# A change to a kernel

A Trainium2 kernel in raw Bass. Each change is traced through the code before it is run; then its result is given, and at the end why.

## The inputs

From the reference program:

~~~python
kernel_name = 'mk_recurrent_d2_jaxref_r4_5af280'
~~~

The reference program's inputs, by name, type and shape:

~~~text
L0_attn_x: float32 [2, 2048, 256]
L0_attn_W_Q: float32 [256, 256]
L0_attn_W_K: float32 [256, 256]
L0_attn_W_V: float32 [256, 256]
L0_attn_W_o: float32 [256, 256]
L0_ffn_centroids: float32 [8, 256]
L0_ffn_ln_g: float32 [8, 256]
L0_ffn_ln_b: float32 [8, 256]
L0_ffn_w1: float32 [8, 1024, 256]
L0_ffn_b1: float32 [8, 1024]
L0_ffn_w2: float32 [8, 256, 1024]
L0_ffn_b2: float32 [8, 256]
L1_attn_Wqkv: float32 [256, 768]
L1_attn_bqkv: float32 [768]
L1_attn_Wproj: float32 [256, 256]
L1_attn_bproj: float32 [256]
L1_ffn_norm_weight: float32 [256]
L1_ffn_gate_weight: bfloat16 [8, 256]
L1_ffn_gate_bias: bfloat16 [8]
L1_ffn_mlp1_weight: bfloat16 [8, 512, 256]
L1_ffn_mlp1_bias: bfloat16 [8, 512]
L1_ffn_mlp2_weight: bfloat16 [8, 256, 256]
L1_ffn_mlp2_bias: bfloat16 [8, 256]
~~~

## The kernel

This version passes the check below. Parts that the changes do not touch are left out, as marked.

~~~python
from contextlib import ExitStack
import numpy as np
import concourse.bass as bass
from concourse import mybir
F32 = mybir.dt.float32
BF16 = mybir.dt.bfloat16
I32 = mybir.dt.int32
U32 = mybir.dt.uint32
ALU = mybir.AluOpType
ACT = mybir.ActivationFunctionType
AX = mybir.AxisListType
P = 128
D = 256
KD = D // P
H = 16
DH = D // H
HG = 4
NG = H // HG
GW = HG * DH
S = 2048
NB = 2
TS = S // P
NT = NB * TS
NU = NG * NB
NE = 8
# ... lines 26 to 30 left out
CH = 512
CT = CH // P
NC = S // CH
NPART = 6
KR = NPART * DH
MR = 2
BIG = -1.0e30
C_ID, C_UP, C_MQ, C_ONE, C_K128, C_SLOT, C_PICK = 0, 128, 256, 384, 512, 576, 656
# ... lines 39 to 50 left out
def rotary_tables():
    inv = np.float32(1.0) / np.float32(10000.0) ** (np.arange(0, DH, 2, dtype=np.float32) / np.float32(DH))
    f = np.arange(S, dtype=np.float32)[:, None] * inv[None, :].astype(np.float32)
    row = np.arange(P) % DH
    lay = lambda a: a.astype(np.float32).T[row // 2]
    return lay(np.cos(f)), lay(np.sin(f)) * np.where(row % 2, 1, -1).astype(np.float32)[:, None]
class Core:
    def __init__(self, nc, stack):
        self.nc, self.stack, self.held = nc, stack, []
    def sb(self, name, shape, dt=F32, stack=None):
        return (stack or self.stack).enter_context(self.nc.sbuf_tensor(name, shape, dt))
    def ps(self, name, cols, dt=F32, stack=None):
        return (stack or self.stack).enter_context(self.nc.psum_tensor(name, [P, cols], dt))
    def sem(self, name):
        return self.stack.enter_context(self.nc.semaphore(name))
    def phase_sem(self, name):
        self.held.append(self.nc.alloc_semaphore(name))
        return self.held[-1]
    def end_phase(self):
        self.nc.clear_and_free_semaphores(self.held)
        self.held = []
        self.nc.all_engine_barrier()
    def dram(self, name, shape, dt=F32):
        return self.nc.dram_tensor(name, shape, dt).ap()
def bc(ap, axis, n):
    ap = ap.unsqueeze(axis)
    shape = list(ap.shape)
    shape[axis] = n
    return ap.to_broadcast(shape)
def load_constants(core, T):
# ... lines 81 to 87 stand in the diff
    zero_done = core.sem("zero_done")
    with nc.Block() as block:
        @block.sync
        def _(sp):
            sp.dma_start(T.cst[:, :], T.cst_dram).then_inc(cst_in, 16)
        @block.gpsimd
        def _(pool):
            pool.memset(T.zero[:, :], 0.0).then_inc(zero_done, 1)
        @block.vector
# ... lines 97 to 104 stand in the diff
    dve.tensor_tensor(var, bs[:, :, 2], bs[:, :, 5], ALU.add).then_inc(merged, 1)
    dve.wait_ge(merged, 6 * call + 3)
    dve.tensor_scalar(mean, mean, 0.5, None, ALU.mult).then_inc(merged, 1)
    dve.tensor_tensor(dif, dif, dif, ALU.mult).then_inc(merged, 1)
    dve.tensor_scalar(var, var, 1.0 / D, EPS, ALU.mult, ALU.add).then_inc(merged, 1)
    dve.wait_ge(merged, 6 * call + 6)
    return dve.scalar_tensor_tensor(var, dif, 0.25, var, ALU.mult, ALU.add)
def norm_project(core, T, L, x_dram, w_dram, X):
    nc = core.nc
# ... lines 114 to 116 left out
    with ExitStack() as st:
        sb = lambda n, s, d=F32: core.sb(f"a{L}_{n}", s, d, st)
        ps = lambda n, c, d=F32: core.ps(f"a{L}_{n}", c, d, st)
        sem = lambda n: core.phase_sem(f"a{L}_{n}")
        w = sb("w", [P, KD, 3 * D])
        bs = [sb(f"bs{k}", [P, NT, 6]) for k in range(2)]
# ... lines 123 to 127 left out
        xT = [sb(f"xT{u}", [P, KD, CH]) for u in range(2)]
        rest_ = [sb(f"rest{u}", [P, CH]) for u in range(2)]
        sp_ = [sb(f"sp{i}", [P, 3, CH], BF16) for i in range(NSP)]
        vs = [sb(f"vs{u}", [P, NG, 2, GW]) for u in range(2)]
        psT = [ps(f"psT{k}", CH) for k in range(KD)]
        NQ = 2 if L else 4
        NV = 2 if L else 1
# ... lines 135 to 148 left out
        hi = sem("hi")
# ... lines 150 to 172 left out
        else:
            cent = sb("cent", [P, KD, NE])
            psC = ps("psC", CH)
            scored = sem("scored")
            aff_left = sem("aff_left")
        tiles = lambda c: range(CT * c, CT * c + CT)
# ... lines 179 to 181 left out
        with nc.Block() as block:
            @block.sync
            def _(sp):
                def load_x(c):
                    sp.dma_start(X[:, CT * c:CT * c + CT, :], xd[:, CT * c:CT * c + CT, :]).then_inc(x_in[c], 16)
# ... lines 187 to 200 left out
                def store_parts(c, blk):
                    n = NBLK * c + blk
                    sp.wait_ge(low, n + 1)
                    dst = T.qk_dram[batch(c)][blk // KD][
# ... lines 205 to 230 left out
            def _(dve):
                calls = [0]
                def statistics(k, c):
# ... lines 234 to 237 left out
                    for t in tiles(c):
                        dve.bn_stats(bs[k][:, t, :], X[:, t, :]).then_inc(stat, 1)
# ... lines 240 to 243 left out
                def normalise(k, c):
                    dve.wait_ge(std_ok[k], c + 1)
                    dve.reciprocal(cols(rstd[k], c), cols(std[k], c)).then_inc(rstd_ok[k], 1)
# ... lines 247 to 276 left out
                def leave_v(c, half):
# ... lines 278 to 281 left out
                    dst = vs[n % 2][:, :, :, :].rearrange("p g t c -> p t g c")
                    src = psV[n % NV][:, :].rearrange("p (t g c) -> p t g c", t=2, g=NG)
# ... lines 284 to 328 left out
            def _(pool):
# ... lines 330 to 333 left out
                for c in range(NCK):
# ... lines 335 to 344 left out
                    if L == 0:
# ... lines 346 to 349 left out
                        lo, end = (SLOT0 + 2) * c // NE, (SLOT0 + 2) * (c + 1) // NE
# ... lines 351 to 355 left out
            def _(act):
# ... lines 357 to 374 left out
                def middle(c, blk):
# ... lines 376 to 473 left out
def scores_of_layer1(core, T):
# ... lines 475 to 477 left out
    with ExitStack() as st:
        sb = lambda n, s, d=F32: core.sb(f"r_{n}", s, d, st)
        ps = lambda n, c, d=F32: core.ps(f"r_{n}", c, d, st)
        sem = lambda n: core.phase_sem(f"r_{n}")
# ... lines 482 to 498 left out
        scored = sem("scored")
# ... lines 500 to 558 left out
def route(core, T, L):
    nc = core.nc
    NCH = L + 1
    NV = NCH * NT
    NS = (SLOT1 if L else SLOT0) + 2
    with ExitStack() as st:
        sb = lambda n, s, d=F32: core.sb(f"t{L}_{n}", s, d, st)
        ps = lambda n, c, d=F32: core.ps(f"t{L}_{n}", c, d, st)
        sem = lambda n: core.phase_sem(f"t{L}_{n}")
# ... lines 568 to 577 left out
        base = sb("base", [P, NE])
        past = sb("past", [P, NS, NE])
        eidf = sb("eidf", [P, NS])
        where = sb("where", [P, NV, NE])
# ... lines 582 to 584 left out
        psS = ps("psS", 512)
        step = sem("step")
# ... lines 587 to 593 left out
        slot = T.cst[:, C_SLOT:C_SLOT + NS]
# ... lines 595 to 678 left out
    rows = T.nf[:, v % NT, :] if L else T.X[:, v, :]
# ... lines 680 to 682 left out
def experts0(core, T):
    nc = core.nc
    with ExitStack() as st:
        sb = lambda n, s, d=F32: core.sb(f"e0_{n}", s, d, st)
        ps = lambda n, c, d=F32: core.ps(f"e0_{n}", c, d, st)
        sem = lambda n: core.phase_sem(f"e0_{n}")
# ... lines 689 to 718 left out
        NS = SLOT0
        with nc.Block() as block:
# ... lines 721 to 766 left out
            def _(act):
# ... lines 768 to 770 left out
                def affine(u, s):
# ... lines 772 to 774 left out
                    for k in range(KD):
                        a = act.activation(xT[u][:, k, :], psT[:, k * P:k * P + P], ACT.Identity,
                                           scale=gbf[:, bass.ds(e * 4 + k, 1)],
# ... lines 778 to 837 left out
def experts1(core, T):
    nc = core.nc
    with ExitStack() as st:
        sb = lambda n, s, d=F32: core.sb(f"e1_{n}", s, d, st)
        ps = lambda n, c, d=F32: core.ps(f"e1_{n}", c, d, st)
        sem = lambda n: core.phase_sem(f"e1_{n}")
        W = 2 * F1
        NPT = 3
# ... lines 846 to 851 left out
        row = sb("row", [P, P], BF16)
# ... lines 853 to 861 left out
        parts = [sb(f"parts{u}", [P, NPT, 2, F1], BF16) for u in range(2)]
        aT = sb("aT", [P, 2, NPT * F1], BF16)
        y = [sb(f"y{u}", [P, 2, D]) for u in range(2)]
        psX = [ps(f"psX{u}", 1024, BF16) for u in range(2)]
# ... lines 866 to 879 left out
        step = sem("step")
# ... lines 881 to 898 left out
        with nc.Block() as block:
# ... lines 900 to 927 left out
            def _(dve):
                dve.sem_inc(clipped, 1)
                pair = psP[:, :].rearrange("p (s f) -> p s f", s=2)
# ... lines 931 to 948 left out
            def _(act):
# ... lines 950 to 984 left out
                def body(n, u):
# ... lines 986 to 998 left out
            def _(pe):
# ... lines 1000 to 1037 left out
                def layer2(n, u):
# ... lines 1039 to 1041 left out
                    for s, e in enumerate(es):
                        dst = psY[u][:, s * D:s * D + D]
# ... lines 1044 to 1056 left out
                def body(n, u):
# ... lines 1058 to 1067 left out
def combine(core, T, L, O, x_dram, w_dram, out_dram):
    nc = core.nc
    NPAIR = NT // 2
    with ExitStack() as st:
        sb = lambda n, s, d=F32: core.sb(f"c{L}_{n}", s, d, st)
        ps = lambda n, c, d=F32: core.ps(f"c{L}_{n}", c, d, st)
        sem = lambda n: core.phase_sem(f"c{L}_{n}")
# ... lines 1075 to 1090 left out
        be = sb("be", [P, NT])
        warm = sb("warm", [P, 1])
        psT = [ps(f"psT{v}", 512) for v in range(2)]
        psS = [ps(f"psS{v}", 512) for v in range(2)]
# ... lines 1095 to 1098 left out
        step = sem("step")
# ... lines 1100 to 1109 left out
        pair = lambda ap, p: ap.rearrange("(t p) d -> p t d", p=P)[:, bass.ds(2 * p, 2), :]
# ... lines 1111 to 1117 left out
        with nc.Block() as block:
            @block.sync
            def _(sp):
# ... lines 1121 to 1125 left out
                def load(p, w4):
                    sp.wait_ge(added, p + 1)
                    sp.dma_start(x[w4][:, :, :], pair(x_dram, p)).then_inc(x_in[w4], 16)
                    sp.wait_ge(mixed, p + 1)
                    sp.dma_start(xn[w4][:, :, :], pair(T.xn_dram, p)).then_inc(x_in[w4], 16)
                def body(p, w4, left):
                    v = w4 % 2
                    sp.wait_ge(added, p + RY + 1)
                    sp.dma_start(pair(out_dram, p), r[v][:, :, :]).then_inc(out[v], 16)
# ... lines 1135 to 1153 left out
            def _(dve):
                dve.sem_inc(mixed, RY)
                dve.sem_inc(biased, 2)
                dve.sem_inc(added, RY)
                NSTEP = 3 if L else 2
                def mix(p, w4):
                    v = w4 % 2
                    va, vb, hb = va2[v], vb2[v], hb2[v]
                    def then(ins, k):
                        ins.then_inc(step, 1)
                        if k:
                            dve.wait_ge(step, NSTEP * p + k)
# ... lines 1166 to 1177 left out
                    else:
# ... lines 1179 to 1189 left out
                        dve.tensor_tensor(fo[v][:, :, :], hb[:, 0], hb[:, 1], ALU.add).then_inc(mixed, 1)
                def finish(p, w4):
# ... lines 1192 to 1194 left out
                    scores = psS[v][:, :].rearrange("p (t d) -> p t d", t=2)
                    if L:
                        dve.tensor_tensor(s0[v][:, :, :], scores, bc(bias[:, :], 1, 2), ALU.add).then_inc(biased, 1)
# ... lines 1198 to 1201 left out
                    else:
                        dve.tensor_tensor(s1[v][:, :, :], scores, g[v][:, :, :], ALU.mult).then_inc(biased, 1)
                        dve.wait_ge(biased, p + 3)
                    dve.wait_ge(out[v], uses(p, v) + 16)
                    dve.tensor_tensor(r[v][:, :, :], s1[v][:, :, :], x[w4][:, :, :], ALU.add).then_inc(added, 1)
                def body(p, w4, left):
# ... lines 1208 to 1211 left out
                if L == 0:
                    dve.wait_ge(alpha_ok, 1)
                    dve.tensor_scalar(be[:, :], al[:, :], -1.0, 1.0, ALU.mult, ALU.add).then_inc(alpha_ok, 1)
# ... lines 1215 to 1220 left out
            def _(act):
                act.sem_inc(oT_ready, 2)
                act.sem_inc(gated, 2)
# ... lines 1224 to 1226 left out
                def stage(p, v):
                    act.wait_ge(turned, p + 1)
                    src = O[:, :, :, :].rearrange("p g t c -> p g (t c)")[:, :, bass.ds(p * (2 * GW), 2 * GW)]
                    act.activation(os_[v][:, :, :].rearrange("p t (g c) -> p g t c", g=NG),
                                   src.rearrange("p g (t c) -> p g t c", t=2), ACT.Copy).then_inc(staged, 1)
                def ahead(p, v):
                    act.wait_ge(turned, p + 3)
                    act.wait_ge(product, p + 1)
                    act.copy(oT[v][:, :, :].rearrange("p t d -> p (t d)"), psT[v][:, :]).then_inc(oT_ready, 1)
# ... lines 1236 to 1238 left out
                def body(p, w4, left):
# ... lines 1240 to 1247 left out
                over_pairs(act, body)
            @block.tensor
            def _(pe):
                pe.sem_inc(turned, 2)
                pe.sem_inc(product, 2)
                pe.wait_ge(w_in, 32 if L else 16)
                def turn(p, v):
                    pe.wait_ge(staged, p + 1)
                    pe.wait_ge(oT_ready, p + 1)
                    for t in range(2):
                        for k in range(KD):
                            c = (t * KD + k) * P
                            m = pe.transpose(psT[v][:, c:c + P], os_[v][:, t, k * P:k * P + P], T.idf)
                    m.then_inc(turned, 1)
                def body(p, w4, left):
                    v = w4 % 2
                    if left >= 1:
                        turn(p + 1, 1 - v)
                    pe.wait_ge(oT_ready, p + 3)
                    pe.wait_ge(biased, p + 1)
                    for t in range(2):
                        for k in range(KD):
                            m = pe.matmul(psS[v][:, t * D:t * D + D], oT[v][:, t, k * P:k * P + P], w[:, k, :],
                                          start=(k == 0), stop=(k == KD - 1))
                    m.then_inc(product, 1)
# ... lines 1273 to 1290 stand in the diff
    return CT * c * (c + 1) // 2 + j
# ... lines 1292 to 1392 stand in the diff
        taken = sem("taken")
# ... lines 1394 to 1458 stand in the diff
                        for v in todo[:4]:
                            scatter_tile(T, L, pool, v, scattered)
                        del todo[:4]
                stage(0)
                stage(1)
                if L:
                    pool.wait_ge(T.cleared[1], 16)
                else:
                    pool.dma_start(T.sorted_dram[1].rearrange("(s p) d -> p s d", p=P),
                                   bc(T.zero[:, 0:D // 2].bitcast(BF16), 1, SLOT1 + 2)).then_inc(T.cleared[1], 16)
                for m in range(NU):
# ... lines 1470 to 1528 stand in the diff
                                    pe.wait_ge(staged, m + 3)
                            a = first_col(c, j)
                            for h in range(HG):
                                x = pe.matmul(psV[32 * h:32 * h + 32, a:CH], va[par][:, j, h, :],
                                              pr[:, (HG * g + h) % NPB, a:CH],
                                              start=(j == 0), stop=(j == CT * c + CT - 1))
                            x.then_inc(valued, 1)
# ... lines 1536 to 1619 stand in the diff
    with ExitStack() as stack:
        core = Core(nc, stack)
        class T:
            pass
        T.cst_dram, T.cos_dram, T.sin_dram = ins["cst"], ins["cos"], ins["sin"]
        T.cent_dram, T.w1_dram, T.w2_dram = ins["cent"], ins["w1"], ins["w2"]
        T.gb0_dram, T.b1_dram, T.b2_dram = ins["gb0"], ins["b1"], ins["b2"]
        T.wqks_dram, T.bqk_dram, T.bv_dram = ins["wqks1"], ins["bqk"], ins["bv"]
        T.bproj_dram = ins["bproj"]
        T.nw_dram, T.gw_dram, T.gb_dram = ins["nw"], ins["gw"], ins["gb"]
        T.m1_dram, T.m2_dram, T.mb1_dram, T.mb2_dram = ins["m1"], ins["m2"], ins["mb1"], ins["mb2"]
        T.qk_dram = [[core.dram(f"qk{b}{i}", [3, D, S], BF16) for i in range(2)] for b in range(NB)]
        T.v_dram = core.dram("v", [NU, P, TS, GW])
        T.xn_dram = core.dram("xn", [NT * P, D])
        x1_dram = core.dram("x1", [NT * P, D])
        T.sorted_dram = [core.dram("sorted0", [(SLOT0 + 2) * P, D]), core.dram("sorted1", [(SLOT1 + 2) * P, D], BF16)]
        T.result_dram = [core.dram("result0", [SLOT0 * P, D]), core.dram("result1", [SLOT1 * P, D])]
        load_constants(core, T)
        T.w1_in = core.sem("w1_in")
        T.w2_in = core.sem("w2_in")
        T.cleared = [core.sem("cleared0"), core.sem("cleared1")]
        T.aff = core.sb("aff", [P, NT, NE])
        T.pos = core.sb("pos", [P, 2 * NT], U32)
        T.eid = core.sb("eid", [P, SLOT1 + 2], I32)
        T.top = core.sb("top", [P, 2, NT])
# ... lines 1645 to 1652 left out
        with ExitStack() as st:
            O = core.sb("O0", [P, NG, NT, GW], F32, st)
            attention(core, T, 0, O)
            combine(core, T, 0, O, ins["x"], ins["wo0"], x1_dram)
        with ExitStack() as st:
# ... lines 1658 to 1664 left out
            O = core.sb("O1", [P, NG, NT, GW], F32, st)
# ... lines 1666 to 1668 left out
def kernel(**inputs):
# ... lines 1670 to 1708 left out
    feed, ins = {}, {}
    for name, v in arrays.items():
        v = _np.ascontiguousarray(v)
        feed["in_" + name] = v
        ins[name] = nc.dram_tensor("in_" + name, v.shape, _mybir.dt.from_np(v.dtype), kind="ExternalInput").ap()
# ... lines 1714 to 1717 left out
~~~

## The check

Each version is built for the chip and then run in the instruction-level simulator with its race detector on. The run must end, and the outputs must be finite and agree with the reference within bounds. A version can fail by a data race, a semaphore race, a deadlock, NaN or inf, wrong values, a read of memory that it has not written, or a refusal by the build. The simulator fills memory that was never written with NaN and refuses most reads of bytes that still belong to an earlier tile.

## Change 1, to the kernel above

~~~diff
--- before.py
+++ after.py
@@ -81,7 +81,8 @@
     nc = core.nc
     T.cst = core.sb("cst", [P, C_COLS])
     T.idb = core.sb("idb", [P, P], BF16)
-    T.mask = core.sb("mask", [P, CH], BF16)
+    T.half_id = core.sb("half_id", [P, 2, P], BF16)
+    T.half_mask = core.sb("half_mask", [P, 2, P], BF16)
     T.zero = core.sb("zero", [P, D])
     T.idf = T.cst[:, C_ID:C_ID + P]
     cst_in = core.sem("cst_in")
@@ -97,8 +98,11 @@
         def _(dve):
             dve.wait_ge(cst_in, 16)
             dve.tensor_copy(T.idb[:, :], T.idf)
-            dve.memset(T.mask[:, 0:CH - P], 0.0)
-            dve.tensor_copy(T.mask[:, CH - P:CH], T.cst[:, C_MQ:C_MQ + P])
+            for part in range(2):
+                rows = lambda a: slice(64 * (a ^ part), 64 * (a ^ part) + 64)
+                for a in range(2):
+                    dve.tensor_copy(T.half_id[64 * a:64 * a + 64, part, :], T.cst[rows(a), C_ID:C_ID + P])
+                    dve.tensor_copy(T.half_mask[64 * a:64 * a + 64, part, :], T.cst[rows(a), C_MQ:C_MQ + P])
 def merge_stats(dve, bs, mean, dif, var, merged, call):
     dve.tensor_tensor(mean, bs[:, :, 1], bs[:, :, 4], ALU.add).then_inc(merged, 1)
     dve.tensor_tensor(dif, bs[:, :, 1], bs[:, :, 4], ALU.subtract).then_inc(merged, 1)
@@ -1273,18 +1277,17 @@
                 turn(0, 0)
                 over_pairs(pe, body)
         core.end_phase()
-def unit_maxima():
-    return [(c, i4, h, kc) for c in range(NC) for i4 in range(CT) for h in range(HG) for kc in range(c + 1)]
-def piece_tiles(c, i4, h, kc):
-    return min(CT, CT * (c - kc) + i4 + 1)
-PIECES = unit_maxima()
+RS = 3
+RM = 2
+PAIRS = HG // 2
+NPB = 16
+AHEAD_AT = HG * 75
+PIECES = [(c, i4, p, kc) for c in range(NC) for i4 in range(CT) for p in range(PAIRS) for kc in range(c + 1)]
 NPIECE = len(PIECES)
-NSCORE = sum(CT * (c + 1) * HG for c in range(NC))
-NGROUP = NSCORE // HG
-AHEAD = [n for n in range(NPIECE) if sum(piece_tiles(*p) for p in PIECES[:n]) >= HG * 58][0]
-RING = 3
-PSTRIDE = -(-NPIECE // RING) * RING
-piece_count = lambda k: PSTRIDE - NPIECE + 1 if k == NPIECE - 1 else 1
+NGROUP = sum(CT * (c + 1) for c in range(NC))
+def piece_tiles(c, i4, p, kc):
+    return 2 * min(CT, CT * (c - kc) + i4 + 1)
+AHEAD = [n for n in range(NPIECE) if sum(piece_tiles(*p) for p in PIECES[:n]) >= AHEAD_AT][0]
 def chunk_end(c):
     return sum(p[0] <= c for p in PIECES)
 def group_number(c, j):
@@ -1292,101 +1295,114 @@
 def maxima_steps(which, lo, hi):
     out = []
     for n in range(lo, hi):
-        out.append(("max", which) + (n,) + PIECES[n])
+        out.append(("max", which) + PIECES[n])
         if n + 1 == chunk_end(PIECES[n][0]):
             out.append(("negate", which, PIECES[n][0]))
     return out
 def attention_plan(kind):
     if kind == "first":
-        return maxima_steps(1, 0, chunk_end(0)) + [("lift", 1, 0, 0), ("lift", 1, 0, 1)]
-    scores = [("score", 0, c, j, h) for c in range(NC) for j in range(CT * (c + 1)) for h in range(HG)]
-    tiles = [min(CT, CT * (s[2] + 1) - s[3]) for s in scores]
-    at = [sum(tiles[:n]) for n in range(NSCORE + 1)]
-    beside = [[] for _ in scores]
+        return maxima_steps(1, 0, chunk_end(1)) + [("lift", 1, 0), ("lift", 1, 1)]
+    halves = [(c, j) for c in range(NC) for j in range(CT * (c + 1))]
+    width = [HG * min(CT, CT * (c + 1) - j) for c, j in halves]
+    at = [sum(width[:n]) for n in range(NGROUP + 1)]
+    beside = [[] for _ in halves]
+    middle = [[] for _ in halves]
     def spread(steps, lo, hi):
-        weight = [piece_tiles(*s[3:]) if s[0] == "max" else 0 if s[0] == "negate" else 1 for s in steps]
+        weight = [piece_tiles(*s[2:]) if s[0] == "max" else 0 for s in steps]
         total, gone = sum(weight), 0
         for s, w in zip(steps, weight):
-            where = lo + (hi - lo) * gone / total
-            slot = max(n for n in range(NSCORE) if at[n] <= where)
+            where = lo + (hi - lo) * (gone + w / 2) / total
+            slot = max(n for n in range(NGROUP) if at[n] <= where)
             beside[slot].append(s)
             if s[0] == "negate":
-                beside[slot + 3].append(("lift", s[1], s[2], 0))
-                beside[slot + 5].append(("lift", s[1], s[2], 1))
+                middle[min(slot // 2 * 2 + 2 + slot % 2 * 2, NGROUP - 2)].append(("lift",) + s[1:])
             gone += w
     if kind == "head":
-        for c in range(1, NC):
-            begin = lambda c: HG * CT * c * (c + 1) // 2
-            spread(maxima_steps(0, chunk_end(c - 1), chunk_end(c)), at[begin(c - 1)], at[begin(c) - 6])
+        spread(maxima_steps(0, chunk_end(1), chunk_end(2)), 0, HG * 22)
+        spread(maxima_steps(0, chunk_end(2), NPIECE), HG * 22, HG * 60)
     else:
-        spread(maxima_steps(0, AHEAD, NPIECE), 0, HG * 70)
+        spread(maxima_steps(0, AHEAD, NPIECE), 0, HG * 60)
     if kind != "tail":
-        spread(maxima_steps(1, 0, AHEAD), HG * (79 if kind == "head" else 71), HG * 133)
-    places = [(), (3,), (1, 3), (1, 3, 3), (0, 1, 2, 3), (0, 1, 2, 3, 3), (0, 0, 1, 2, 3, 3)]
+        spread(maxima_steps(1, 0, AHEAD), HG * 60, HG * 134)
     plan = []
-    for n in range(0, NSCORE, HG):
-        _, _, c, j, _ = scores[n]
-        others = [x for b in beside[n:n + HG] for x in b]
-        place = places[len(others)] if len(others) < len(places) else \
-            [(HG + 1) * k // len(others) for k in range(len(others))]
-        for h in range(HG):
-            plan.append(scores[n + h])
-            plan += [x for x, p in zip(others, place) if p == h]
-        if j:
-            plan.append(("value", 0, c, j - 1))
-        elif c:
-            plan += [("value", 0, c - 1, CT * c - 1), ("take", 0, c - 1)]
-        elif kind != "head":
-            plan += [("value", -1, NC - 1, CT * NC - 1), ("take", -1, NC - 1)]
-        plan += [x for x, p in zip(others, place) if p == HG]
-        if j == 2 and (c or kind != "head"):
-            plan.append(("finish", 0, c - 1) if c else ("finish", -1, NC - 1))
+    for n in range(0, NGROUP, 2):
+        c, j = halves[n]
+        end = []
+        for v in range(2):
+            others = beside[n + v]
+            cut = (len(others) + 1) // 2
+            plan += [("scores", c, j + v, 0)] + others[:cut] + [("scores", c, j + v, 2)] + others[cut:]
+            if v == 0:
+                if j:
+                    last = [(0, c, j - 2)]
+                elif c:
+                    last = [(0, c - 1, CT * c - 2)]
+                else:
+                    last = [] if kind == "head" else [(-1, NC - 1, CT * NC - 2)]
+                for w, cc, jj in last:
+                    plan += [("value", w, cc, jj), ("value", w, cc, jj + 1)]
+                    if cc != c or w:
+                        end.append(("take", w, cc))
+                plan += middle[n]
+                if j == 2 and (c or kind != "head"):
+                    plan.append(("finish", 0, c - 1) if c else ("finish", -1, NC - 1))
+        plan += end
     if kind == "tail":
-        plan += [("value", 0, NC - 1, CT * NC - 1), ("take", 0, NC - 1), ("finish", 0, NC - 1)]
+        c = NC - 1
+        plan += [("value", 0, c, CT * NC - 2), ("value", 0, c, CT * NC - 1), ("take", 0, c), ("finish", 0, c)]
     return plan
 class Plan:
     def __init__(self, kind):
-        self.steps, self.bank = [], 0
-        self.last_use = {}
+        self.steps, self.score_slot = [], {}
+        ns = nm = 0
         for s in attention_plan(kind):
-            self.steps.append((s, self.bank))
-            if s[0] == "lift":
-                self.last_use["lift", s[1], s[2]] = self.bank
-            self.bank += s[0] in ("lift", "finish")
+            self.steps.append((s, nm if s[0] in ("max", "finish", "negate") else ns))
+            if s[0] == "scores":
+                for h in range(s[3], s[3] + 2):
+                    self.score_slot[s[1], s[2], h] = ns
+                    ns += 1
+            ns += s[0] == "lift"
+            nm += s[0] in ("max", "finish")
+        self.last_s, self.last_m = ns - 1, nm - 1
+        self.scores, self.maxima = -(-ns // RS) * RS, -(-nm // RM) * RM
+    def fills_s(self, slot):
+        return self.scores - self.last_s if slot == self.last_s else 1
+    def fills_m(self, slot):
+        return self.maxima - self.last_m if slot == self.last_m else 1
 def attention(core, T, L, O):
     nc = core.nc
     first, head, body, tail = (Plan(k) for k in ("first", "head", "body", "tail"))
+    plan_of = lambda m: head if m == 0 else tail if m == NU - 1 else body
+    before_s = lambda m: first.scores + (head.scores + (m - 1) * body.scores if m else 0)
     with ExitStack() as st:
         sb = lambda n, s, d=F32: core.sb(f"s{L}_{n}", s, d, st)
         ps = lambda n, c, d=F32: core.ps(f"s{L}_{n}", c, d, st)
         sem = lambda n: core.phase_sem(f"s{L}_{n}")
         raw = [sb(f"raw{u}", [P, TS, GW]) for u in range(2)]
         va = [sb(f"va{u}", [P, TS, HG, 32]) for u in range(2)]
-        qT = [sb(f"qT{u}", [P, HG, S], BF16) for u in range(2)]
-        kT = [sb(f"kT{u}", [P, HG, S], BF16) for u in range(2)]
-        NPB = 8
+        qX = [sb(f"qX{u}", [P, PAIRS, S], BF16) for u in range(2)]
+        kX = [sb(f"kX{u}", [P, PAIRS, S], BF16) for u in range(2)]
+        qY = [sb(f"qY{u}", [P, PAIRS, S], BF16) for u in range(2)]
+        kY = [sb(f"kY{u}", [P, PAIRS, S], BF16) for u in range(2)]
         pr = sb("pr", [P, NPB, CH])
-        masked = [sb(f"masked{i}", [P, CH], BF16) for i in range(2)]
         piece = sb("piece", [P, CT, HG, NC])
         nm = sb("nm", [P, CT, HG])
-        nmp = sb("nmp", [P, CT, HG, MR], BF16)
+        nmp = [sb(f"nmp{i}", [P, CT, 2, PAIRS, MR], BF16) for i in range(2)]
+        rows = [sb(f"rows{u}", [HG * MR, CH], BF16) for u in range(2)]
         osb = sb("osb", [P, CH])
         rcp = sb("rcp", [P, CT, HG])
-        psM = [ps(f"psM{i}", CH) for i in range(RING)]
-        psS = [ps(f"psS{i}", CH) for i in range(RING)]
+        psM = [ps(f"psM{i}", 2 * CH) for i in range(RM)]
+        psS = [ps(f"psS{i}", CH) for i in range(RS)]
         psV = ps("psV", CH)
-        psX = ps("psX", 512)
-        psXb = psX[:, :].bitcast(BF16)
         loaded = [sem(f"loaded{u}") for u in range(2)]
         stack_in = [sem(f"stack_in{u}") for u in range(2)]
         pad_ok = sem("pad_ok")
         staged = sem("staged")
-        bank_full = sem("bank_full")
-        bank_free = sem("bank_free")
         rowscores = sem("rowscores")
         reduced = sem("reduced")
         row_max = sem("row_max")
         max_split = sem("max_split")
+        lift_in = sem("lift_in")
         scored = sem("scored")
         exped = sem("exped")
         valued = sem("valued")
@@ -1394,65 +1410,91 @@
         rcp_ok = sem("rcp_ok")
         scattered = sem("scattered")
         cut = sem("cut")
-        held = sem("held")
         O2 = O[:, :, :, :].rearrange("p n t c -> p (n t c)")
-        QPART = (0, 0, 1, 0, 1, 2)
-        KPART = (0, 1, 0, 2, 1, 0)
-        STACK = 16 * 2 * NPART
+        MAIN = ((0, 0), (0, 1), (1, 0), (1, 1))
+        MINOR = ((0, 2), (2, 0))
+        SIDE = (slice(0, 64), slice(64, P))
+        YROWS = len(MINOR) * DH
+        SMALL = (slice(0, YROWS + MR), slice(64, 64 + YROWS + MR))
+        MAXROW = (YROWS, 64 + YROWS)
+        STACK = 16 * 2 * 2 * NPART
+        LIFT = 16 * HG
         def segments(eng, emit):
-            emit(first, -1, 1, 0, None)
-            emit(head, 0, 0, first.bank, first)
-            base = first.bank + head.bank
+            emit(first, -1, 1, 0, 0)
+            emit(head, 0, 0, first.scores, first.maxima)
+            bs, bm = first.scores + head.scores, first.maxima + head.maxima
             with eng.Fori(0, NU // 2 - 1) as i:
-                emit(body, 2 * i + 1, 1, 2 * body.bank * i + base, head)
-                emit(body, 2 * i + 2, 0, 2 * body.bank * i + base + body.bank, body)
-            emit(tail, NU - 1, 1, base + (NU - 2) * body.bank, body)
-        def lifted(plan, before, c, bank0):
-            if ("lift", 0, c) in plan.last_use:
-                return bank0 + plan.last_use["lift", 0, c] + 2
-            plans = (head, body) if before is head else (before,)
-            return bank0 - min(x.bank - x.last_use["lift", 1, c] for x in plans) + 2
+                emit(body, 2 * i + 1, 1, 2 * body.scores * i + bs, 2 * body.maxima * i + bm)
+                emit(body, 2 * i + 2, 0, 2 * body.scores * i + bs + body.scores,
+                     2 * body.maxima * i + bm + body.maxima)
+            emit(tail, NU - 1, 1, bs + (NU - 2) * body.scores, bm + (NU - 2) * body.maxima)
         def first_col(c, j):
             return max(0, j - CT * c) * P
         with nc.Block() as block:
             @block.sync
             def _(sp):
-                for m in range(NU):
+                def load_unit(m):
                     u = m % 2
                     if m >= 2:
-                        sp.wait_ge(scored, NSCORE * (m - 1))
-                    for which, dst, parts in ((0, qT, QPART), (1, kT, KPART)):
-                        for i, part in enumerate(parts):
-                            src = T.qk_dram[m % NB][which][part, m // NB * GW:m // NB * GW + GW, :]
-                            sp.dma_start(dst[u][i * DH:i * DH + DH, :, :],
-                                         src.rearrange("(h d) t -> d h t", h=HG)).then_inc(stack_in[u], 16)
+                        sp.wait_ge(valued, NGROUP * (m - 1) + 4)
+                    for which, big, small in ((0, qX, qY), (1, kX, kY)):
+                        src = T.qk_dram[m % NB][which]
+                        for dst, table in ((big, MAIN), (small, MINOR)):
+                            for i, parts in enumerate(table):
+                                for a in range(2):
+                                    r = 64 * a + i * DH
+                                    heads = src[parts[which], m // NB * GW:m // NB * GW + GW, :]                                        .rearrange("(b a d) t -> a d b t", a=2, d=DH)[a]
+                                    sp.dma_start(dst[u][r:r + DH, :, :], heads).then_inc(stack_in[u], 16)
                     sp.wait_ge(staged, m + 1)
                     sp.dma_start(raw[u][:, :, :], T.v_dram[m]).then_inc(loaded[u], 16)
+                def lift(plan, n, base):
+                    for step, slot in plan.steps:
+                        if step[0] != "lift":
+                            continue
+                        _, which, c = step
+                        m = n + which
+                        sp.wait_ge(exped, base + slot + plan.fills_s(slot) + RS)
+                        for h in range(HG):
+                            a, row = h % 2, h % 2 * HG + h // 2 * MR
+                            sp.dma_start(qY[m % 2][MAXROW[a]:MAXROW[a] + MR, h // 2, c * CH:c * CH + CH],
+                                         rows[c % 2][row:row + MR, :]).then_inc(lift_in, 16)
+                sp.sem_inc(lift_in, 2 * LIFT)
+                load_unit(0)
+                load_unit(1)
+                lift(first, -1, 0)
+                for m in range(NU):
+                    if 1 <= m < NU - 1:
+                        load_unit(m + 1)
+                    lift(plan_of(m), m, before_s(m))
+                sp.wait_ge(lift_in, LIFT * (NU * NC + 2))
             @block.gpsimd
             def _(pool):
                 pool.sem_inc(staged, 2)
+                pads = [0]
+                def pad(ins):
+                    pads[0] += 1
+                    ins.then_inc(pad_ok, 1)
+                    pool.wait_ge(pad_ok, pads[0])
                 for u in range(2):
-                    pool.memset(va[u][:, :, :, DH:32], 0.0).then_inc(pad_ok, 1)
-                    pool.wait_ge(pad_ok, 2 * u + 1)
-                    pool.memset(kT[u][KR:KR + MR, :, :], 1.0).then_inc(pad_ok, 1)
-                    pool.wait_ge(pad_ok, 2 * u + 2)
-                for u in range(2):
-                    pool.memset(va[u][:, :, :, DH:DH + 1], 1.0).then_inc(pad_ok, 1)
-                pool.wait_ge(pad_ok, 6)
+                    for a in range(2):
+                        pad(pool.memset(kY[u][MAXROW[a]:MAXROW[a] + MR, :, :], 1.0))
+                    pad(pool.memset(va[u][:, :, :, DH:32], 0.0))
+                    pad(pool.memset(va[u][:, :, :, DH:DH + 1], 1.0))
                 fill = pool.to_reg(0.0)
                 todo = list(range(2 * NT)) if L else []
                 def stage(m):
                     u = m % 2
                     pool.wait_ge(loaded[u], 16 * (m // 2) + 16)
-                    pool.wait_ge(valued, NGROUP * (m - 1) + 2 if m >= 2 else 2)
+                    if m >= 2:
+                        pool.wait_ge(valued, NGROUP * (m - 1) + 4)
                     pool.tensor_copy(va[u][:, :, :, 0:DH], raw[u][:, :, :].rearrange("p t (h d) -> p t h d", h=HG))\
                         .then_inc(staged, 1)
                 def cut_chunk(m, c):
                     for j in range(CT * c, CT * (c + 1)):
-                        g = group_number(c, j)
-                        lo = HG * g % NPB
+                        lo = HG * group_number(c, j) % NPB
                         a = first_col(c, j)
-                        pool.wait_ge(exped, NSCORE * m + HG * (g + 1) + RING)
+                        slot = plan_of(m).score_slot[c, j, HG - 1]
+                        pool.wait_ge(exped, before_s(m) + slot + plan_of(m).fills_s(slot) + RS)
                         block_ = pr[:, lo:lo + HG, a:a + P]
                         pool.affine_select(block_, block_, [[0, HG], [1, P]], ALU.is_ge, fill, 0, -1)\
                             .then_inc(cut, 1)
@@ -1470,59 +1512,69 @@
                     cut_chunk(m, 0)
                     if 1 <= m < NU - 1:
                         stage(m + 1)
-                    cut_chunk(m, 1)
-                    cut_chunk(m, 2)
-                    cut_chunk(m, 3)
+                    for c in range(1, NC):
+                        cut_chunk(m, c)
                 if L:
                     pool.wait_ge(scattered, 16 * 2 * NT)
             @block.tensor
             def _(pe):
-                pe.sem_inc(valued, 2)
-                pe.wait_ge(pad_ok, 6)
-                def emit(plan, n, u, bank0, before):
-                    for step, bank in plan.steps:
+                pe.sem_inc(valued, 4)
+                pe.wait_ge(pad_ok, 8)
+                def emit(plan, n, u, base_s, base_m):
+                    for step, slot in plan.steps:
                         kind, which = step[0], step[1]
                         par = (u + which) % 2
                         m = n + which
                         if kind == "max":
-                            _, _, k, c, i4, h, kc = step
-                            if k == 0:
+                            _, _, c, i4, p, kc = step
+                            if (c, i4, p, kc) == (0, 0, 0, 0):
                                 pe.wait_ge(stack_in[par], STACK // 2 * (m - par) + STACK)
-                            pe.wait_ge(reduced, PSTRIDE * m + k + 1)
+                            pe.wait_ge(reduced, base_m + slot + 1)
+                            bank = [psM[slot % RM][:, a * CH:a * CH + CH] for a in range(2)]
                             i = CT * c + i4
-                            w = P * piece_tiles(c, i4, h, kc)
-                            x = pe.matmul(psM[k % RING][:, 0:w], qT[par][0:KR, h, i * P:i * P + P],
-                                          kT[par][0:KR, h, kc * CH:kc * CH + w], start=True, stop=True)
-                            x.then_inc(rowscores, piece_count(k))
+                            w = P * piece_tiles(c, i4, p, kc) // 2
+                            for a in range(2):
+                                x = pe.matmul(bank[a][:, 0:w], qX[par][SIDE[a], p, i * P:i * P + P],
+                                              kX[par][SIDE[a], p, kc * CH:kc * CH + w], start=True, stop=(kc < c))
+                            if kc == c:
+                                for part in range(2):
+                                    for a in range(2):
+                                        x = pe.matmul(bank[a][:, w - P:w], T.half_id[SIDE[a], part, :],
+                                                      T.half_mask[SIDE[a], part, :], start=False, stop=(part == 1))
+                            x.then_inc(rowscores, plan.fills_m(slot))
                         elif kind == "lift":
-                            _, _, c, pair = step
-                            if pair == 0:
-                                pe.wait_ge(max_split, NC * m + c + 1)
-                            pe.wait_ge(bank_free, bank0 + bank + 1)
-                            for hh in range(2):
-                                for i4 in range(CT):
-                                    x = pe.transpose(psXb[KR:KR + MR, hh * CH + i4 * P:hh * CH + i4 * P + P],
-                                                     nmp[:, i4, 2 * pair + hh, :], T.idb[:, :])
-                            x.then_inc(bank_full, 1)
-                        elif kind == "score":
-                            _, _, c, j, h = step
-                            k = HG * group_number(c, j) + h
-                            if j == 0 and h == 0:
-                                pe.wait_ge(bank_free, lifted(plan, before, c, bank0))
-                            pe.wait_ge(exped, NSCORE * m + (k + 1 if k else RING))
-                            dst = psS[k % RING]
+                            _, _, c = step
+                            pe.wait_ge(max_split, NC * m + c + 1)
+                            pe.wait_ge(exped, base_s + slot + 1)
+                            dst = psS[slot % RS][:, :].bitcast(BF16)
+                            for i4 in range(CT):
+                                x = pe.transpose(dst[0:HG * MR, i4 * P:i4 * P + P],
+                                                 nmp[c % 2][:, i4, :, :, :].rearrange("p a b r -> p (a b r)"), T.idb[:, :])
+                            x.then_inc(scored, plan.fills_s(slot))
+                        elif kind == "scores":
+                            _, c, j, h0 = step
+                            m, par = n, u
+                            if j == 0 and h0 == 0:
+                                pe.wait_ge(lift_in, LIFT * (NC * m + c + 3))
                             a = first_col(c, j)
-                            x = pe.matmul(dst[:, a:CH], kT[par][0:KR + MR, h, j * P:j * P + P],
-                                          qT[par][0:KR + MR, h, c * CH + a:c * CH + CH],
-                                          start=True, stop=True)
-                            x.then_inc(scored, 1)
+                            keys, queries = slice(j * P, j * P + P), slice(c * CH + a, c * CH + CH)
+                            for opens, side, kk, qq in ((True, SIDE, kX, qX), (False, SMALL, kY, qY)):
+                                for i in range(2):
+                                    k = slot + i
+                                    if opens:
+                                        pe.wait_ge(exped, base_s + k + 1)
+                                    x = pe.matmul(psS[k % RS][:, a:CH], kk[par][side[i], h0 // 2, keys],
+                                                  qq[par][side[i], h0 // 2, queries], start=opens, stop=not opens)
+                                    if not opens:
+                                        x.then_inc(scored, plan.fills_s(k))
                         elif kind == "value":
                             _, _, c, j = step
                             g = group_number(c, j)
                             if j >= CT * c:
                                 pe.wait_ge(cut, TS * m + j + 1)
                             else:
-                                pe.wait_ge(exped, NSCORE * m + HG * (g + 1) + RING)
+                                last = plan.score_slot[c, j, HG - 1]
+                                pe.wait_ge(exped, base_s + last + plan.fills_s(last) + RS)
                             if j == 0:
                                 pe.wait_ge(taken, NC * m + c + 1)
                                 if c == 0:
@@ -1536,84 +1588,79 @@
                         elif kind == "finish":
                             _, _, c = step
                             pe.wait_ge(taken, NC * m + c + 2)
-                            pe.wait_ge(bank_free, bank0 + bank + 1)
+                            pe.wait_ge(reduced, base_m + slot + 1)
                             for i4 in range(CT):
-                                x = pe.transpose(psX[:, i4 * P:i4 * P + P], osb[:, i4 * P:i4 * P + P], T.idf)
-                            x.then_inc(bank_full, 1)
+                                x = pe.transpose(psM[slot % RM][:, i4 * P:i4 * P + P], osb[:, i4 * P:i4 * P + P],
+                                                 T.idf)
+                            x.then_inc(rowscores, plan.fills_m(slot))
                 segments(pe, emit)
             @block.scalar
             def _(act):
-                act.sem_inc(exped, RING)
+                act.sem_inc(exped, RS)
                 act.sem_inc(taken, 1)
-                def emit(plan, n, u, bank0, before):
-                    for step, bank in plan.steps:
+                def emit(plan, n, u, base_s, base_m):
+                    for step, slot in plan.steps:
                         kind, which = step[0], step[1]
-                        par = (u + which) % 2
                         m = n + which
                         if kind == "lift":
-                            _, _, c, pair = step
-                            act.wait_ge(bank_full, bank0 + bank + 1)
-                            act.copy(qT[par][KR:KR + MR, 2 * pair:2 * pair + 2, c * CH:c * CH + CH],
-                                     psXb[KR:KR + MR, :].rearrange("p (h q) -> p h q", h=2)).then_inc(bank_free, 1)
+                            _, _, c = step
+                            act.wait_ge(scored, base_s + slot + 1)
+                            act.wait_ge(lift_in, LIFT * (NC * m + c + 1))
+                            act.copy(rows[c % 2][:, :], psS[slot % RS][:, :].bitcast(BF16)[0:HG * MR, 0:CH])\
+                                .then_inc(exped, plan.fills_s(slot))
                         elif kind == "take":
                             _, _, c = step
-                            act.wait_ge(valued, NGROUP * m + group_number(c, CT * (c + 1)) + 2)
+                            act.wait_ge(valued, NGROUP * m + group_number(c, CT * (c + 1)) + 4)
                             act.copy(osb[:, :], psV[:, :]).then_inc(taken, 1)
-                        elif kind == "score":
-                            _, _, c, j, h = step
+                        elif kind == "scores":
+                            _, c, j, h0 = step
                             g = group_number(c, j)
-                            k = HG * g + h
                             a = first_col(c, j)
-                            act.wait_ge(scored, NSCORE * m + k + 1)
-                            if h == 0:
-                                act.wait_ge(valued, NGROUP * m + g + 1)
-                            act.activation(pr[:, k % NPB, a:CH], psS[k % RING][:, a:CH],
-                                           ACT.Exp, scale=float(DH) ** -0.5).then_inc(exped, 1)
+                            for i in range(2):
+                                k = slot + i
+                                act.wait_ge(scored, base_s + k + 1)
+                                if h0 + i == 0:
+                                    act.wait_ge(valued, NGROUP * n + g + 1)
+                                act.activation(pr[:, (HG * g + h0 + i) % NPB, a:CH], psS[k % RS][:, a:CH],
+                                               ACT.Exp, scale=float(DH) ** -0.5).then_inc(exped, plan.fills_s(k))
                 segments(act, emit)
             @block.vector
             def _(dve):
-                dve.sem_inc(bank_free, 1)
-                dve.sem_inc(reduced, RING)
-                def emit(plan, n, u, bank0, before):
-                    for step, bank in plan.steps:
+                dve.sem_inc(reduced, RM)
+                def emit(plan, n, u, base_s, base_m):
+                    for step, slot in plan.steps:
                         kind, which = step[0], step[1]
-                        par = (u + which) % 2
                         m = n + which
                         if kind == "max":
-                            _, _, k, c, i4, h, kc = step
-                            dve.wait_ge(rowscores, PSTRIDE * m + k + 1)
-                            w = P * piece_tiles(c, i4, h, kc)
-                            if kc < c:
-                                dve.tensor_reduce(piece[:, i4, h, kc:kc + 1], psM[k % RING][:, 0:w], AX.X, ALU.max,
-                                                  negate=True).then_inc(reduced, piece_count(k))
-                            else:
-                                dve.wait_ge(reduced, PSTRIDE * m + k - 1 + RING)
-                                dve.sem_inc(held, 1)
-                                dve.tensor_tensor_reduce(masked[k % 2][:, 0:w], psM[k % RING][:, 0:w],
-                                                         T.mask[:, CH - w:CH], -1.0, -BIG, ALU.add, ALU.min,
-                                                         piece[:, i4, h, kc:kc + 1])\
-                                    .then_inc(reduced, piece_count(k))
+                            _, _, c, i4, p, kc = step
+                            dve.wait_ge(rowscores, base_m + slot + 1)
+                            w = P * piece_tiles(c, i4, p, kc) // 2
+                            dve.tensor_reduce(piece[:, i4, 2 * p:2 * p + 2, kc],
+                                              psM[slot % RM][:, :].rearrange("p (a k) -> p a k", a=2)[:, :, 0:w],
+                                              AX.X, ALU.max, negate=True).then_inc(reduced, plan.fills_m(slot))
                         elif kind == "negate":
                             _, _, c = step
                             g = NC * m + c
-                            dve.wait_ge(reduced, PSTRIDE * m + chunk_end(c) + RING)
+                            last = slot - 1
+                            dve.wait_ge(reduced, base_m + last + plan.fills_m(last) + RM)
                             dve.tensor_reduce(nm[:, :, :], piece[:, :, :, 0:c + 1], AX.X, ALU.min)\
                                 .then_inc(row_max, 1)
                             dve.wait_ge(row_max, 2 * g + 1)
-                            dve.tensor_copy(nmp[:, :, :, 0], nm[:, :, :]).then_inc(row_max, 1)
+                            nm_ = nm[:, :, :].rearrange("p t (b a) -> p t a b", a=2)
+                            dve.tensor_copy(nmp[c % 2][:, :, :, :, 0], nm_).then_inc(row_max, 1)
                             dve.wait_ge(row_max, 2 * g + 2)
-                            dve.tensor_tensor(nmp[:, :, :, 1], nm[:, :, :], nmp[:, :, :, 0], ALU.subtract)\
+                            dve.tensor_tensor(nmp[c % 2][:, :, :, :, 1], nm_, nmp[c % 2][:, :, :, :, 0], ALU.subtract)\
                                 .then_inc(max_split, 1)
                         elif kind == "finish":
                             _, _, c = step
-                            dve.wait_ge(bank_full, bank0 + bank + 1)
-                            view = psX[:, :].rearrange("p (t h w) -> p t h w", t=CT, h=HG)
+                            dve.wait_ge(rowscores, base_m + slot + 1)
+                            view = psM[slot % RM][:, 0:CH].rearrange("p (t h w) -> p t h w", t=CT, h=HG)
                             dve.reciprocal(rcp[:, :, :], view[:, :, :, DH]).then_inc(rcp_ok, 1)
                             dve.wait_ge(rcp_ok, NC * m + c + 1)
                             dst = O2[:, bass.ds(m * (TS * GW) + c * CT * GW, CT * GW)]
                             dve.tensor_tensor(dst.rearrange("p (t h d) -> p t h d", t=CT, h=HG),
                                               view[:, :, :, 0:DH], bc(rcp[:, :, :], 3, DH), ALU.mult)\
-                                .then_inc(bank_free, 1)
+                                .then_inc(reduced, plan.fills_m(slot))
                 segments(dve, emit)
         core.end_phase()
 def build(nc, ins, out):
~~~

### Trace

1. Hunks in order.
 - Constants: `T.mask` goes; `T.half_id` and `T.half_mask` [P,2,P] arrive, filled by VectorE copies.
 - Plan constants: RS=3, RM=2, PAIRS=2, NPB=16, and `PIECES` over head pairs.
 - `attention_plan` and `Plan`: steps by two-head `scores`, one `lift` per chunk, and separate slot counts for psS and psM with padded last increments.
 - Buffers: qX, kX, qY, kY replace qT and kT; `nmp` doubles; `rows` arrives; `masked` and psX go; psM becomes 2 tensors of 2*CH.
 - SP: `load_unit` issues 24 DMAs; `lift` issues 4 DMAs on `lift_in`.
 - Pool: pads on `pad_ok`, then new waits on `valued` and `exped`.
 - PE: row-sided maxima, a mask by matmul, a lift into psS, and scores in two accumulating parts.
 - ACT: lift copy to `rows`, and exps by slot. DVE: one reduce over two banks, `nmp[c % 2]`, and finish from psM.

2. PSUM: psM is 2 x 4 KiB = 4 banks, psS 3, psV 1, so 8 in all, which fits. SBUF: qT/kT took 4 x 16 KiB and the new eight take 8 x 8 KiB, equal. `pr` grows by 16 KiB, `masked` returns 2 KiB, and `rows` adds 2 KiB. The full total needs lines left out (T.X, T.nf, weights), so it cannot be formed.

3. Is the mask complete? For side a, part 0 holds rows 64a and part 1 holds rows 64(a^1), so the two products over 64 rows add to I^T·mask. Columns `w - P:w` are the diagonal tile, since w = P*(i4+1) when kc == c. The block end in `load_constants` stands between these copies and their use. Closed.

4. Do row tiles collide in a bank? The Trainium skill's PSUM page forbids different row tiles writing one bank × quadrant together. In maxima, side a writes `psM[...][:, a * CH:a * CH + CH]`, a bank of its own, and the mask matmuls keep `SIDE[a]`. In scores, side i writes psS[(slot+i)%3], and `SMALL[i]` starts at 0 or 64 like `SIDE[i]`. Bank reuse waits for `exped`. Closed.

5. Operand contents. MAIN gives 4*16 = 64 rows per side; MINOR gives 32 rows plus 2 maximum rows at 32 and 96. `(b a d) t -> a d b t` puts head 2b+a on side a. kY's rows 32:34 and 96:98 are set by Pool (4 pads per u, total 8, as `pe.wait_ge(pad_ok, 8)`). The transpose orders rows a*4+b*2+r, and SP reads `h % 2 * HG + h // 2 * MR`, the same. The maxima omit the minor products, but the row shift cancels in the division by column DH. Values hold.

6. Slot counts. PE waits `exped` >= base+k+1 with 3 given at the start: slot k-3 is free. The last slot pads to a multiple of 3. For instance, 164 slots pad to 165, the last slot 163 adds 2, and the next plan's bank 1 waits for base+2, which only that increment reaches. psM works alike with RM=2. NGROUP = 40, and 160 slots of `pr` modulo 16 is 0. Exp of group g waits `valued` >= 40n+g+1 with 4 given, so group g-4 is consumed. Closed.

7. Is there a cycle? SP's `load_unit(2)` waits `valued` >= 44: all of unit 0's values, whose last two come after unit 1's first scores. Those scores need unit 1's lift of chunk 0, which SP issued in `lift(head, 0, ...)` before. `staged` starts at 2 and Pool's stage(0) gives 3, enough for unit 2. Lift placement: in head, chunk 2's negate lies by position 22 and its scores begin at 36; chunk 3's lies by 60 and its scores begin at 78. Ahead work: chunk weights are 40, 104, 168, 232, so chunk 1's negate lies near 60+74*144/300, about 96, before the `NGROUP - 2` clamp. No cycle found.

8. `stack_in`: 2*6*2 = 24 DMAs, 384 = `STACK`, and PE waits for the whole of each unit. The next unit on the same u is issued only after `valued` passes the earlier unit. Such a count has no foreign increment in it. `loaded[u]` is split by u too.

9. `lift_in` is one semaphore for every lift. It starts at `sp.sem_inc(lift_in, 2 * LIFT)` = 128, with LIFT = 64 per lift. Does anything keep one lift's DMAs from counting for another? The `first` plan ends with `("lift", 1, 0), ("lift", 1, 1)`. ACT's lift 0 waits `lift_in` >= 64 and lift 1 waits >= 128, both already met. ACT copies into rows[0] and rows[1] and raises `exped`. SP's only wait before each group of 4 DMAs is on `exped`. So SP issues lift 0's four DMAs and then lift 1's four, with no wait on lift 0's landing.

10. PE's first scores wait `LIFT * (NC * m + c + 3)` = 192 for m=0, c=0. With both lifts in flight the semaphore runs from 128 to 256. The 64 needed may come from any mixture of lift 0's and lift 1's increments. The Trainium skill's DMA page says that completion is not FIFO per issuing engine, and that two DMAs in flight on one semaphore can let a wait pass before the first has landed. It asks for one semaphore per in-flight slot. PE could thus read qY[0][32:34, :, 0:512] before lift 0 wrote it.

11. Could another wait close it? PE's earlier waits are on `pad_ok`, `max_split`, `exped`, `stack_in` and `reduced`; none follows a lift DMA's completion. ACT's next lift (chunk 2) waits >= 192, again while lift 1 may still be adding, so rows[0] could be rewritten before its DMAs have read it. The same holds for unit m+1's chunks 0 and 1, lifted during unit m: the ACT wait covers only lifts up to two back. The final `sp.wait_ge(lift_in, LIFT * (NU * NC + 2))` covers the total only at the end. The question of step 9 stays open: nothing closes it.

12. `nmp[c % 2]`: rewriting for a lift two later follows maxima that PE issues after the first lift's transposes. In `first`, chunks 0 and 1 use different buffers, and head's chunk 2 maxima follow both lifts. `osb`: take c waits for `valued` of chunk c, whose last values come after finish c-1. Both close.

13. Weighing: layout, banks, counts and order of steps hold where printed. The fault met first is the wait of 192 on `lift_in` at the first scores, with two lifts' DMAs outstanding by construction. It is a semaphore wait that different increments can meet. The stale read of qY behind it is only possible, since DMA timing may favour lift 0. The forecast is a semaphore race, with some room for a detector that takes DMAs of one queue as ordered.

Verdict before the run: it fails with a semaphore race (chance of passing: 27 in 100).

### Result

The version failed with a semaphore race.

~~~text
SemaphoreRace: PE (I-3231) waits for semaphore $116 s0_lift_in >= 192, which can be met by SP (I-2457) (incremented it to 144), SP (I-2458) (incremented it to 160), SP (I-2459) (incremented it to 176), SP (I-2460) (incremented it to 192) and also by SP (I-2460) (incremented it to 192), SP (I-2462) (incremented it to 208), SP (I-2463) (incremented it to 224), SP (I-2464) (incremented it to 240): on hardware the wait may pass after either.
~~~

## Trying a fix

Steps 9 to 11 found this. PE's 192 on `s0_lift_in` is 128 given plus lift 0's 64 (I-2457 to I-2460); I-2462 to I-2464 belong to lift 1. Each parity of `rows` needs its own semaphore, which also repairs ACT's reuse wait.

~~~diff
--- before.py
+++ after.py
@@ -1403,5 +1403,5 @@
         row_max = sem("row_max")
         max_split = sem("max_split")
-        lift_in = sem("lift_in")
+        lift_in = [sem(f"lift_in{u}") for u in range(2)]
         scored = sem("scored")
         exped = sem("exped")
@@ -1458,6 +1458,7 @@
                             a, row = h % 2, h % 2 * HG + h // 2 * MR
                             sp.dma_start(qY[m % 2][MAXROW[a]:MAXROW[a] + MR, h // 2, c * CH:c * CH + CH],
-                                         rows[c % 2][row:row + MR, :]).then_inc(lift_in, 16)
-                sp.sem_inc(lift_in, 2 * LIFT)
+                                         rows[c % 2][row:row + MR, :]).then_inc(lift_in[c % 2], 16)
+                for v in range(2):
+                    sp.sem_inc(lift_in[v], LIFT)
                 load_unit(0)
                 load_unit(1)
@@ -1467,5 +1468,6 @@
                         load_unit(m + 1)
                     lift(plan_of(m), m, before_s(m))
-                sp.wait_ge(lift_in, LIFT * (NU * NC + 2))
+                for v in range(2):
+                    sp.wait_ge(lift_in[v], LIFT * (NU * NC // 2 + 1))
             @block.gpsimd
             def _(pool):
@@ -1556,5 +1558,5 @@
                             m, par = n, u
                             if j == 0 and h0 == 0:
-                                pe.wait_ge(lift_in, LIFT * (NC * m + c + 3))
+                                pe.wait_ge(lift_in[c % 2], LIFT * (NC // 2 * m + c // 2 + 2))
                             a = first_col(c, j)
                             keys, queries = slice(j * P, j * P + P), slice(c * CH + a, c * CH + CH)
@@ -1606,5 +1608,5 @@
                             _, _, c = step
                             act.wait_ge(scored, base_s + slot + 1)
-                            act.wait_ge(lift_in, LIFT * (NC * m + c + 1))
+                            act.wait_ge(lift_in[c % 2], LIFT * (NC // 2 * m + c // 2 + 1))
                             act.copy(rows[c % 2][:, :], psS[slot % RS][:, :].bitcast(BF16)[0:HG * MR, 0:CH])\
                                 .then_inc(exped, plan.fills_s(slot))
~~~

A semaphore now has one lift in flight: SP issues the next of that parity after `exped`, which follows ACT's wait for the previous one. Later increments are thus ordered after those PE counts. The counts are 64 given plus 64 per lift, and NC = 4 keeps the parity across units. One more semaphore is used. The main risk is a second fault in the large rewrite that this race hid. Chance of passing: 77 in 100.

The patched version failed with a data race.

~~~text
RaceCondition: Single-core race (core 0)
WRITE(s0_rcp) without proper synchronization with prior op READ(s0_rcp) which is DVE instruction #1238, but this WRITE is only synchronized with DVE instructions through #1237.
Prior Instruction I-12312 : DVE TensorTensor wait:S[s0_rcp_ok]>=31 out=[dt.float32@O0_set+7680:[[8192, 128], [1, 256]]] in=[dt.float32@s0_psM0_set:[[1024, 128], [32, 16], [1, 16]], dt.float32@s0_rcp_set:[[16, 128], [1, 16], [0, 16]]] op=AluOpType.mult  update:S[s0_reduced]++1
Current Instruction I-12314 : DVE Reciprocal wait:S[s0_rowscores]>=672 out=[dt.float32@s0_rcp_set:[[16, 128], [1, 16]]] in=[dt.float32@s0_psM1_set+16:[[1024, 128], [32, 16]]]  update:S[s0_rcp_ok]++1
~~~

### A second try, on top of the first

The first cause was right: the semaphore race is gone, and a data race it hid shows, of the change itself. I-12312 is the last read of `rcp` in the tail's finish of chunk 2 (`rcp_ok` 4*7+2+1 = 31). I-12314 is the reciprocal of chunk 3's finish, in the next psM slot, no maxima between. It waits `rowscores` >= 672, so its slot is 671. PE waited only for `reduced` >= 672, which is 2 given plus slots 0 to 669, while the read is slot 670. Moving finish from the single psX to psM with RM = 2 lost the wait on the previous finish. VectorE must wait for its previous slot; `base_m + slot + RM`, here 673, counts it. Other rewrites of `piece`, `nm` and `nmp` already follow waits on `row_max` or `reduced`.

~~~diff
--- before.py
+++ after.py
@@ -1657,4 +1657,5 @@
                             _, _, c = step
                             dve.wait_ge(rowscores, base_m + slot + 1)
+                            dve.wait_ge(reduced, base_m + slot + RM)
                             view = psM[slot % RM][:, 0:CH].rearrange("p (t h w) -> p t h w", t=CT, h=HG)
                             dve.reciprocal(rcp[:, :, :], view[:, :, :, DH]).then_inc(rcp_ok, 1)
~~~

Only VectorE raises `reduced`, and every slot before this finish has been issued by it, so the count is reached and no deadlock follows. Padded last increments lie inside `base_m`, so slot 0 of a plan would also be counted right. The run had reached the last finish of layer 0, and layer 1 uses the same plans. What remains is the end of layer 0, the scatter beside layer 1, and the final values. Chance of passing: 84 in 100.

The patched version passed the check.

The run confirms both parts together. The per-parity semaphores were borne out alone by the first try's message, which was another fault; the patched version was not run on a chip. It cures both faults. Each finish now also waits for the `psM` slot just before it, which is more order than `rcp` needs where a maximum lies between two finishes. The patch takes back no part of the change.

## Why change 1 failed

Two rules decide it. A wait meant for one group of in-flight DMAs must not be one that another group's increments can meet: this comes from the message and from the Trainium skill's DMA page. Before the change ACT copied the lifts itself, guarded by `bank_free`, with no DMA. The four DMAs within a lift may share a semaphore, since every wait asks for all of them.

The second rule comes from the second message: a buffer of which there is one copy, such as `rcp`, needs, before VectorE rewrites it, a wait or an explicit drain that covers its previous use. A ring of two `psM` slots makes PE wait only for the slot two back. The single `psX` had made it wait for the previous finish.

A chip could be harmed by the first fault (not run). The printed DMA has two partitions outermost, so by that page k = 2 and SP posts 14 of 16 at once. Lift 0 gives 56 early, and one DMA of lift 1 supplies the missing 8. PE could then read maximum rows of `qY` before they are written.

The trace in hindsight. The forecast was right. Steps 9 and 10 decided it: start 128, threshold 192, two lifts outstanding. Step 11 is false for chunk 2 of unit 0: "ACT's next lift (chunk 2) waits >= 192, again while lift 1 may still be adding". Its negate falls beside group 7, so its lift goes to `middle[10]`, in chunk 1. PE's chunk 1 scores, from group 4, have by then waited for 256, the whole total of lifts 0 and 1. In later units chunk 2's lift comes in chunk 0, at `middle[2]`, before any such wait, and there the worry stands. Its remark on unit m+1 holds for chunk 1, whose wait counts through chunk 3 while chunk 0's lift may be in flight, but not for chunk 0.

The result settles the doubt of step 13 about DMAs of one queue counting as ordered. Step 2 left its space total open because of left-out lines; the patched version was built and passed. Step 6 closed the reuse of the psM banks, and step 12 that of `nmp` and `osb`, but the trace did not take up `rcp`, which has one buffer beside two psM slots. That was the second fault, so step 13 goes too far where it says that the order of steps holds. Step 1 gives `load_unit` 24 DMAs: those are the ones on `stack_in`, and the load of `raw` makes 25.

To carry over. When a change replaces an engine's copy by DMAs counted on one semaphore, list which groups can be in flight at each wait. A threshold meant for the earlier group is sound if the later group's increments are ordered after the wait, or after the increments that the wait counts. The patch relies on the second: SP issues the next lift of a parity only after ACT has waited for the previous one. When a single buffer becomes a ring, check also each other buffer that the old wait protected.
